# A change to a kernel

A Trainium2 kernel in raw Bass. Each change is traced through the code before it is run; then its result is given, and at the end why.

## The inputs

From the reference program:

~~~python
kernel_name = 'mk_prb_d1_jaxref_r8_7ed714'
~~~

The reference program's inputs, by name, type and shape:

~~~text
L0_attn_x: float32 [4, 512, 128]
L0_attn_nm_w1: float32 [128, 128]
L0_attn_nm_b1: float32 [128]
L0_attn_nm_w2: float32 [128, 128]
L0_attn_nm_b2: float32 [128]
L0_attn_q_w: float32 [128, 128]
L0_attn_q_b: float32 [128]
L0_attn_k_w: float32 [128, 128]
L0_attn_k_b: float32 [128]
L0_attn_v_w: float32 [128, 128]
L0_attn_v_b: float32 [128]
L0_ffn_gamma: float32 [128]
L0_ffn_beta: float32 [128]
L0_ffn_Wr: float32 [128, 8]
L0_ffn_br: float32 [8]
L0_ffn_W1: float32 [8, 128, 512]
L0_ffn_b1: float32 [8, 512]
L0_ffn_W2: float32 [8, 512, 128]
L0_ffn_b2: float32 [8, 128]
~~~

## The kernel

This version passes the check below. Parts that the changes do not touch are left out, as marked.

~~~python
import concourse.bass as bass
from concourse import mybir
from contextlib import ExitStack
def build(nc, x, nm_w1, nm_b1, nm_w2, nm_b2, q_w, q_b, k_w, k_b, v_w, v_b,
          gamma, beta, Wr, br, W1, b1, W2, b2, out):
    f32 = mybir.dt.float32
    i32 = mybir.dt.int32
    u32 = mybir.dt.uint32
    bf16 = mybir.dt.bfloat16
    f16 = mybir.dt.float16
    ALU = mybir.AluOpType
    ACT = mybir.ActivationFunctionType
    AX = mybir.AxisListType.X
    P = 128
    B, S, H = x.shape
    E, _, F = W1.shape
    K = 2
    N = B * S
    TB = S // P
    NT = N // P
    TK = NT * K
    FC = F // P
    HALF = 32
    WIN = P + 2 * HALF
    CH = WIN - P
    PADK = (TB + 1) * P
    EPS = 1e-5
    SCALE = float(H) ** -0.5
    NEG = -1e30
    ROW = H + 2
    G0, GD = H, H + 1
    NW = N * K // P
    NP = NW + E - 1
# ... lines 34 to 39 stand in the diff
    UG = 8
    CFIRST = 8
# ... lines 42 to 51 left out
    with ctx:
        def sb(name, shape, dt=f32):
            return ctx.enter_context(nc.sbuf_tensor(name, shape, dt))
        def sem(name):
            return ctx.enter_context(nc.semaphore(name))
        ident = sb("ident", [P, P])
# ... lines 58 to 65 stand in the diff
        iota_p = sb("iota_p", [P, 1])
        told_v = sb("told_v", [P, TK], f16)
        iota_s = sb("iota_s", [P, P, UG], f16)
        iota_j = sb("iota_j", [P, NP])
        iota_l = sb("iota_l", [P, NP])
# ... lines 71 to 73 left out
        w2_sb = sb("w2_sb", [H, H])
        wkqv = sb("wkqv", [H, 3, H])
        w2T = sb("w2T", [H, H])
# ... lines 77 to 85 stand in the diff
        cols = sb("cols", [P, NR])
        brows = sb("brows", [E * FC, P])
# ... lines 88 to 94 left out
        x_sb = sb("x_sb", [P, NT, H])
        xn = sb("xn", [P, NT, H])
        zrow = sb("zrow", [P, NT, ROW])
# ... lines 98 to 105 stand in the diff
        scaled = sb("scaled", [P, NT, E])
# ... lines 107 to 126 left out
        didx = sb("didx", [P, NW], i32)
        gidx = sb("gidx", [P, NW], i32)
        kth = sb("kth", [P, NW], i32)
        kthf = sb("kthf", [P, NW])
        didxp = sb("didxp", [P, WP])
# ... lines 132 to 160 left out
        xnT = tmp[:, 0:B * S].rearrange("p (b s) -> p b s", b=B)
# ... lines 162 to 174 left out
        bank = [ctx.enter_context(nc.psum_tensor(f"bank{i}", [P, 512], f32)) for i in range(8)]
        def tiles(i):
            return bank[i][:, :].rearrange("p (t c) -> p t c", t=TB)
# ... lines 178 to 187 stand in the diff
        told_ps = bank[4][:, 0:NW]
        bias_ps = bank[4][:, NW:NW + FC * NP].rearrange("p (c j) -> p c j", c=FC)
        s_ps = [[bank[i][:, :].rearrange("p (t c) -> p t c", t=2) for i in two] for two in ((0, 1), (2, 3))]
        pTa_ps, pTb_ps, pv_ps = tiles(7), tiles(6), tiles(5)
        h_ps = [tiles(i) for i in (0, 1, 2)]
        last_ps = [bank[i][:, 0:P] for i in (6, 7)]
        y_ps = [bank[i][:, 0:H] for i in (3, 5)]
        win_ps, c_ps = bank[4][:, 0:P], bank[4][:, P:P + H]
        x_in = [sem(f"x_in{b}") for b in range(B)]
        xg_in = [sem(f"xg_in{i}") for i in range(NW)]
        yk_in = [sem(f"yk_in{b}") for b in range(B)]
        w1c_in = [sem(f"w1c_in{i}") for i in range(4)]
        (gb_in, wr_in, br_in, rows_in, brows_in, b1e_in, b2_in, w1_in, w2_in, wkqv_in, vb_in, W2_in, z_out,
# ... lines 201 to 220 stand in the diff
            return slice(TB * b, TB * b + TB)
# ... lines 222 to 228 left out
        def _(sp):
# ... lines 230 to 259 left out
            for i, ts in enumerate(PARTS):
                sp.wait_ge(out_ok, i + 1)
                sp.dma_start(ot[:, ts, :], acc[:, ts, :]).then_inc(stored, 16)
            sp.wait_ge(stored, 16 * len(PARTS))
        @block.gpsimd
# ... lines 265 to 325 stand in the diff
                g.indirect_dma_start(ysel[:, :], bass.IndirectOffsetOnAxis(ap=pidx[:, j:j + 1], axis=0),
                                     ys[:, j, :], None, bounds_check=K * N - 1, oob_is_err=False).then_inc(y_out, 16)
        @block.vector
        def _(dve):
# ... lines 330 to 343 left out
            def norm_stats(b):
# ... lines 345 to 347 left out
                last.then_inc(stat, 1)
                dve.wait_ge(stat, 2 * b + 1)
                for t in range(TB * b, TB * b + TB):
# ... lines 351 to 395 stand in the diff
            last.then_inc(best_ok, 1)
            dve.wait_ge(best_ok, 1)
            v_.tensor_tensor(rel[:, :, :], best[:, :, :], best[:, :, 0:1].to_broadcast([P, NT, E]),
# ... lines 399 to 413 left out
            v_.tensor_reduce(esum[:, :], erel[:, :, :], AX, ALU.add).then_inc(esum_ok, 1)
            dve.wait_ge(esum_ok, 1)
            v_.reciprocal(zrow[:, :, G0], esum[:, :]).then_inc(esum_ok, 1)
# ... lines 417 to 425 stand in the diff
                ins.then_inc(place_step, 1)
                dve.wait_ge(place_step, steps[0])
# ... lines 428 to 438 left out
            then(v_.tensor_scalar(pos_r[:, :], pos[:, :], P - 1, None, ALU.bitwise_and))
            with nc.allow_low_precision("whole numbers below 128 are exact in float16"):
                v_.tensor_copy(wf[:, :], pos_w[:, :])
# ... lines 442 to 447 stand in the diff
                v_.tensor_tensor(told[:, :, :, :], in_win[:, :, :, :],
                                 told_v[:, :].rearrange("p (g u) -> p g u", u=UG).unsqueeze(2).to_broadcast(wide),
                                 ALU.mult).then_inc(told_ok, 1)
# ... lines 451 to 454 left out
            def maxima(b):
                for h in range(2):
                    dve.wait_ge(s_t, 2 * b + h + 1)
                    v_.tensor_reduce(nmax[:, b % 2, 2 * h:2 * h + 2], s_ps[b % 2][h][:, :, 0:WIN], AX, ALU.max,
# ... lines 459 to 466 stand in the diff
                v_.reciprocal(pinv[:, b % 2, :], psums[:, b % 2, :]).then_inc(pinv_ok, 1)
            def attended(b):
                dve.wait_ge(base_ok, 2 * b + 2)
                dve.wait_ge(pinv_ok, b + 1)
                dve.wait_ge(pv_t, b + 1)
                for i in range(TB):
# ... lines 473 to 517 stand in the diff
                                     count[:, 0:E - 1].unsqueeze(1).to_broadcast([P, NP, E - 1]), ALU.mult).then_inc(rows_step, 1)
                elif step == 1:
# ... lines 520 to 539 left out
                elif step == 7:
                    dve.wait_ge(rows_step, 7)
                    v_.tensor_reduce(seld[:, :], sel[:, :, :].rearrange("p e j -> p j e"), AX, ALU.add)
                    v_.tensor_tensor(under[:, :], under[:, :], over[:, :], ALU.add).then_inc(rows_step, 1)
                elif step == 8:
# ... lines 545 to 550 stand in the diff
                    dve.wait_ge(y_t, j - 3)
                for c in range(FC - 1):
                    last = v_.tensor_scalar(hT[:, j % 4, c, :], h_ps[j % 3][:, c, :], minb[:, c, j:j + 1],
                                            nmaxb[:, c, j:j + 1], ALU.add, ALU.max)
                last.then_inc(hT_ok, 1)
# ... lines 556 to 563 left out
            def constant_step(i):
                e, c = divmod(i, FC)
                if i == 0:
                    dve.wait_ge(W2_in, 16)
                    dve.wait_ge(b2_in, 16)
                    dve.wait_ge(rb1_ok, 1)
                else:
                    dve.wait_ge(csum_ok, i)
# ... lines 572 to 579 stand in the diff
                    relu_step(j + 2)
# ... lines 581 to 586 stand in the diff
                if j == CSTEPS + 2:
# ... lines 588 to 594 stand in the diff
                                                ALU.add).then_inc(c_ok, 1)
            dve.wait_ge(c_ok, NT)
# ... lines 597 to 602 left out
        def _(act):
            a_ = nc.scalar
            for i, src in enumerate((gamma, beta)):
                act.dma_start(rows[i:i + 1, :], src.unsqueeze(0)).then_inc(gb_in, 16)
            act.dma_start(wr_sb[:, :], Wr).then_inc(wr_in, 16)
# ... lines 608 to 626 stand in the diff
            def keys(b):
                act.wait_ge(k_t, b + 1)
                a_.activation(kT[:, b, HALF:HALF + S], k_ps[:, :], ACT.Identity, bias=kqb[:, 0:1]).then_inc(k_ok, 1)
            def queries(b):
                act.wait_ge(q_t, b + 1)
                a_.activation(qT[:, b, :], q_ps[:, :], ACT.Identity, bias=qbs[:, 0:1], scale=SCALE).then_inc(q_ok, 1)
            act.wait_ge(cols_t, 1)
            a_.activation(cols[:, 0:2], cols_ps[:, 0:2], ACT.Copy).then_inc(cols_ok, 1)
# ... lines 635 to 681 stand in the diff
                    for i in (2 * h, 2 * h + 1):
                        last = a_.activation(prob[:, b % 2, i, :], s_ps[b % 2][h][:, i % 2, 0:WIN], ACT.Exp,
                                             bias=nmax[:, b % 2, i:i + 1], accum_out=psums[:, b % 2, i:i + 1])
                    last.then_inc(prob_ok, 1)
            def probs_turned(b):
                act.wait_ge(pT_t, b + 1)
                a_.activation(pTa[:, :, :], pTa_ps, ACT.Copy).then_inc(pTa_ok, 1)
            def window_turned(w):
                act.wait_ge(win_t, w + 1)
                a_.activation(xgT[:, w, :], win_ps, ACT.Identity,
                              bias=cols[:, BE:BE + 1], scale=cols[:, GA:GA + 1]).then_inc(xgT_ok, 1)
            def relu_last(j):
# ... lines 694 to 697 left out
                act.wait_ge(g_ok, j + 1)
                a_.activation(hT[:, j % 4, FC - 1, :], hT[:, j % 4, FC - 1, :], ACT.Identity,
# ... lines 700 to 721 stand in the diff
                    known.update(zip(range(j, NP), experts_of(j, min(GR, NP - j), mybir.EngineType.Activation)))
                if j + LEAD < NW:
# ... lines 724 to 728 left out
                a_.activation(ys[:, j, :], y_ps[j % 2], ACT.Copy,
                              scale=gatep[:, bass.ds(j + E - 1 - known[j], 1)]).then_inc(ys_ok, 1)
# ... lines 731 to 733 left out
                              yt[:, TB * b + TB // 2:TB * b + TB, :, :]).then_inc(yk_in[b], 16)
# ... lines 735 to 762 stand in the diff
                pe.wait_ge(k_ok, b) if b >= 1 else pe.wait_ge(fold_ok, 1)
                t_.matmul(k_ps[:, :], fold[:, 0, :], h1T[:, b, HALF:HALF + S], start=True, stop=True).then_inc(k_t, 1)
            def queries(b):
                pe.wait_ge(q_ok, b) if b >= 1 else pe.wait_ge(rb1_ok, 1)
                t_.matmul(q_ps[:, :], fold[:, 1, :], h1T[:, b, HALF:HALF + S], start=True, stop=True).then_inc(q_t, 1)
            def values(b):
# ... lines 769 to 776 stand in the diff
                    if i == TB - 1:
                        last.then_inc(v_t, 1)
                if b == B - 1:
                    last.then_inc(v4_t, 1)
# ... lines 781 to 786 stand in the diff
                                     mask[:, i:i + 1, :].to_broadcast([P, NT - i, E]),
                                     start=False, stop=i == NT - 1, skip_group_check=True)
                last.then_inc(rank_t, 1)
# ... lines 790 to 797 left out
            def scores(b):
                if b == 0:
                    pe.wait_ge(fold_ok, 1)
                    pe.wait_ge(vb_ok, 1)
# ... lines 802 to 807 stand in the diff
                pe.wait_ge(q_ok, b + 1)
                for h in range(2):
                    for i in (2 * h, 2 * h + 1):
                        t_.matmul(s_ps[b % 2][h][:, i % 2, 0:WIN], qT[:, b, i * P:(i + 1) * P],
                                  kT[:, b, i * P:i * P + WIN], start=True, stop=False)
                        last = t_.matmul(s_ps[b % 2][h][:, i % 2, 0:WIN], identb[:, :], band[:, i, :], start=False, stop=True)
                    last.then_inc(s_t, 1)
            def turn_probs(b):
                pe.wait_ge(prob_ok, 2 * b + 2)
                if b >= 1:
# ... lines 818 to 824 stand in the diff
                    last = t_.transpose(pTb_ps[0:CH, i, :], prob[:, b % 2, i, P:WIN], ident[:, :])
                last.then_inc(pT_t, 1)
            def attend(b):
                pe.wait_ge(pTa_ok, b + 1)
# ... lines 829 to 834 stand in the diff
                last.then_inc(pv_t, 1)
            def pair_biases():
                pe.wait_ge(oh8_ok, 1)
                pe.wait_ge(b1e_in, 16)
                for c in range(FC):
                    last = t_.matmul(bias_ps[:, c, :], b1e[:, c * P:(c + 1) * P], oh8[:, :], start=True, stop=True)
                last.then_inc(bias_t, 1)
            def turn_window(w):
# ... lines 843 to 918 stand in the diff
                    known.update(zip(range(j, NP), experts_of(j, min(GR, NP - j), mybir.EngineType.PE)))
# ... lines 920 to 931 left out
            def second(j):
# ... lines 933 to 936 left out
                for c in range(FC):
                    last = t_.matmul(y_ps[j % 2], hT[:, j % 4, c, :],
                                     W2s[:, bass.ds(known[j], 1), c, :].rearrange("p o h -> p (o h)"),
# ... lines 940 to 950 stand in the diff
                if j + LEAD < NW:
                    turn_window(j + LEAD)
# ... lines 953 to 980 left out
~~~

## The check

Each version is built for the chip and then run in the instruction-level simulator with its race detector on. The run must end, and the outputs must be finite and agree with the reference within bounds. A version can fail by a data race, a semaphore race, a deadlock, NaN or inf, wrong values, a read of memory that it has not written, or a refusal by the build. The simulator fills memory that was never written with NaN and refuses most reads of bytes that still belong to an earlier tile.

## Change 1, to the kernel above

~~~diff
--- before.py
+++ after.py
@@ -34,6 +34,7 @@
     WP = NP + E - 1
     NOWHERE = float(1 << 20)
     WARMUP = 26
+    WARMER = 26
     MID = N * K // 2
     LEAD = 4
     GR = 8
@@ -58,8 +59,7 @@
         upper = sb("upper", [P, P], bf16)
         ones = sb("ones", [P, P], bf16)
         ones_f = sb("ones_f", [P, P])
-        expo = sb("expo", [P, 2, TB])
-        center = sb("center", [P, P])
+        expo = sb("expo", [P, NT])
         identb = sb("identb", [P, P], bf16)
         band = sb("band", [P, TB, WIN], bf16)
         iota_e = sb("iota_e", [P, E])
@@ -77,9 +77,9 @@
         fold = sb("fold", [H, 3, H])
         wr_sb = sb("wr_sb", [H, E])
         wg = sb("wg", [H, E])
-        wgc = sb("wgc", [H, E])
         br_bc = sb("br_bc", [P, E])
         vb_bc = sb("vb_bc", [P, H])
+        vb_sb = sb("vb_sb", [P, H])
         NR = 6
         GA, BE, NB1, NB2, QB, KB = range(NR)
         rows = sb("rows", [NR, H])
@@ -98,8 +98,10 @@
         acc = sb("acc", [P, NT, H])
         stats = sb("stats", [P, NT, 6])
         mv = sb("mv", [P, NT, 2])
-        var2 = sb("var2", [P, B, 2, TB])
-        root = sb("root", [P, B, 2, TB])
+        var = sb("var", [P, NT])
+        root = sb("root", [P, NT])
+        var2 = sb("var2", [P, NT])
+        root2 = sb("root2", [P, NT])
         nmr = sb("nmr", [P, NT])
         sdev = sb("sdev", [P, NT])
         r2 = sb("r2", [P, NT])
@@ -178,10 +180,10 @@
         cols_ps, brow_ps = bank[5][:, 0:NR], bank[5][:, 0:E * FC]
         w2T_ps = bank[7][:, 0:H]
         fold_ps = bank[0][:, 0:3 * H].rearrange("p (a c) -> p a c", a=3)
-        wgc_ps, sums_ps = bank[1][:, 0:E], bank[1][:, E:2 * E]
+        sums_ps = bank[4][:, NT * E:NT * E + E]
         kqb_ps, vb_ps = bank[1][:, 2 * E:2 * E + 2], bank[1][:, H:2 * H]
-        x_ps = [tiles(i) for i in (3, 2)]
-        xT_ps, h1_ps, k_ps, q_ps = tiles(3), bank[2], bank[7], bank[5]
+        xT_ps = [tiles(i) for i in (3, 6)]
+        h1_ps, k_ps, q_ps = bank[2], bank[7], bank[5]
         v_ps, v4_ps = [tiles(i) for i in (6, 5)], tiles(7)
         logit_ps = bank[4][:, 0:NT * E].rearrange("p (t e) -> p t e", e=E)
         rank_ps = bank[6][:, 0:(NT + 1) * E].rearrange("p (t e) -> p t e", e=E)
@@ -201,20 +203,20 @@
          y_out, stored,
          ) = [sem(n) for n in (
              "gb_in wr_in br_in rows_in brows_in b1e_in b2_in w1_in w2_in wkqv_in vb_in W2_in z_out y_out stored ").split()]
-        (ident_ok, const_step, consts, iotas, zeros_ok, warm_ok, stat, xn_dve, rows_step, var_ok, root_ok, post, r2_ok, xn_act, z_ok,
-         cols_t, cols_ok, wg_ok, wgc_t, wgc_ok, w2T_t, w2T_ok, brb_ok, fold_t, fold_ok, kqb_t, kqb_ok, vb_ok,
-         brow_t, rb1_ok, x_t, xT_ok, xn_t, xnT_ok, logit_t, scaled_ok, lg_ok, best_ok, idx_ok, rel_ok, erel_ok,
+        (ident_ok, const_step, consts, iotas, slots_ok, zeros_ok, warm_ok, stat, xn_dve, rows_step, var_ok, root_ok, post, r2_ok, xn_act, z_ok,
+         cols_t, cols_ok, wg_ok, w2T_t, w2T_ok, brb_ok, fold_t, fold_ok, kqb_t, kqb_ok, vb_ok,
+         brow_t, rb1_ok, xn_t, xnT_act, xnT_dve, logit_t, scaled_ok, lg_ok, best_ok, idx_ok, rel_ok, erel_ok,
          esum_ok, gate_ok, onehot, mask_ok, rank_t, place_step, told_ok, in_slot_ok, told_t, gidx_ok, ej_ok,
-         oh8_ok, pidx_ok, bias_t, bias_ok, h1_t, h1_ok, k_t, k_ok, q_t, q_ok, v_t, v_ok, v4_t, v4_ok, s_t,
+         oh8_ok, pidx_ok, bias_t, bias_ok, h1_t, h1_ok, k_t, k_ok, q_t, q_ok, v_t, v_dve, v_act, v4_t, v4_ok, s_t,
          nmax_ok, prob_ok, pT_t, pTa_ok, pTb_ok, pinv_ok, pv_t, base_ok, acc_ok, win_t, xgT_ok, gatep_ok, h_t,
-         hT_ok, g_ok, hl_ok, y_t, ys_ok, csum_ok, c_t, c_ok, ctot_ok, sum_ok, out_ok,
+         hT_ok, g_ok, hl_ok, y_t, ys_ok, csum_ok, c_t, c_ok, ctot_ok, vbb_ok, vadd_ok, sum_ok, out_ok,
          ) = [sem(n) for n in (
-             "ident_ok const_step consts iotas zeros_ok warm_ok stat xn_dve rows_step var_ok root_ok post r2_ok xn_act z_ok cols_t "
-             "cols_ok wg_ok wgc_t wgc_ok w2T_t w2T_ok brb_ok fold_t fold_ok kqb_t kqb_ok vb_ok brow_t rb1_ok x_t "
-             "xT_ok xn_t xnT_ok logit_t scaled_ok lg_ok best_ok idx_ok rel_ok erel_ok esum_ok gate_ok onehot "
+             "ident_ok const_step consts iotas slots_ok zeros_ok warm_ok stat xn_dve rows_step var_ok root_ok post r2_ok xn_act z_ok cols_t "
+             "cols_ok wg_ok w2T_t w2T_ok brb_ok fold_t fold_ok kqb_t kqb_ok vb_ok brow_t rb1_ok "
+             "xn_t xnT_act xnT_dve logit_t scaled_ok lg_ok best_ok idx_ok rel_ok erel_ok esum_ok gate_ok onehot "
              "mask_ok rank_t place_step told_ok in_slot_ok told_t gidx_ok ej_ok oh8_ok pidx_ok bias_t bias_ok h1_t "
-             "h1_ok k_t k_ok q_t q_ok v_t v_ok v4_t v4_ok s_t nmax_ok prob_ok pT_t pTa_ok pTb_ok pinv_ok pv_t "
-             "base_ok acc_ok win_t xgT_ok gatep_ok h_t hT_ok g_ok hl_ok y_t ys_ok csum_ok c_t c_ok ctot_ok sum_ok "
+             "h1_ok k_t k_ok q_t q_ok v_t v_dve v_act v4_t v4_ok s_t nmax_ok prob_ok pT_t pTa_ok pTb_ok pinv_ok pv_t "
+             "base_ok acc_ok win_t xgT_ok gatep_ok h_t hT_ok g_ok hl_ok y_t ys_ok csum_ok c_t c_ok ctot_ok vbb_ok vadd_ok sum_ok "
              "out_ok ").split()]
         block = ctx.enter_context(nc.Block())
         def of(b):
@@ -265,61 +267,68 @@
         def _(pool):
             g = nc.gpsimd
             g.memset(ident[:, :], 0.0)
-            g.memset(expo[:, :, :], -0.5).then_inc(const_step, 1)
+            g.memset(expo[:, :], -0.5).then_inc(const_step, 1)
             pool.wait_ge(const_step, 1)
             g.affine_select(out=ident[:, :], in_=ident[:, :], compare_op=ALU.not_equal, fill=1.0,
-                            base=0, pattern=[[-1, P]], channel_multiplier=1).then_inc(ident_ok, 1)
-            g.memset(center[:, :], -1.0 / P).then_inc(const_step, 1)
-            pool.wait_ge(const_step, 2)
-            g.affine_select(out=center[:, :], in_=center[:, :], compare_op=ALU.not_equal, fill=1.0 - 1.0 / P,
                             base=0, pattern=[[-1, P]], channel_multiplier=1).then_inc(ident_ok, 1)
             def numbers(to, pattern, per_row=0, base=0):
                 return g.iota(to, pattern=pattern, base=base, channel_multiplier=per_row,
                               allow_small_or_imprecise_dtypes=True)
+            g.memset(upper[:, :], 0.0).then_inc(const_step, 1)
+            g.memset(identb[:, :], 0.0).then_inc(const_step, 1)
             g.memset(band[:, :, :], 0.0).then_inc(const_step, 1)
+            pool.wait_ge(const_step, 2)
+            g.affine_select(out=upper[:, :], in_=upper[:, :], compare_op=ALU.is_ge, fill=1.0,
+                            base=0, pattern=[[-1, P]], channel_multiplier=1)
+            pool.wait_ge(const_step, 3)
+            g.affine_select(out=identb[:, :], in_=identb[:, :], compare_op=ALU.not_equal, fill=1.0,
+                            base=0, pattern=[[-1, P]], channel_multiplier=1).then_inc(consts, 1)
             numbers(iota_e[:, :], [[1, E]])
             numbers(iota_p[:, :], [[0, 1]], 1)
-            numbers(told_v[:, :], [[1, TK]], TK, -MID)
-            numbers(iota_s[:, :, :], [[1, P], [0, UG]]).then_inc(iotas, 1)
+            numbers(told_v[:, :], [[1, TK]], TK, -MID).then_inc(iotas, 1)
             def roots(b):
                 pool.wait_ge(var_ok, b + 1)
-                g.tensor_tensor(root[:, b, :, :], var2[:, b, :, :], expo[:, :, :], ALU.pow).then_inc(root_ok, 1)
+                g.tensor_tensor(root[:, of(b)], var[:, of(b)], expo[:, of(b)], ALU.pow).then_inc(root_ok, 1)
+            def reach(step):
+                if step == 0:
+                    pool.wait_ge(const_step, 4)
+                    g.affine_select(out=band[:, :, :], in_=band[:, :, :], compare_op=ALU.is_ge, fill=NEG,
+                                    base=0, pattern=[[0, TB], [1, WIN]], channel_multiplier=-1).then_inc(const_step, 1)
+                elif step == 1:
+                    pool.wait_ge(const_step, 5)
+                    g.affine_select(out=band[:, :, :], in_=band[:, :, :], compare_op=ALU.is_ge, fill=NEG,
+                                    base=2 * HALF, pattern=[[0, TB], [-1, WIN]], channel_multiplier=1).then_inc(const_step, 1)
+                else:
+                    pool.wait_ge(const_step, 6)
+                    g.memset(band[:, 0, 0:HALF], NEG)
+                    g.memset(band[:, TB - 1, HALF + P:WIN], NEG).then_inc(consts, 1)
+            reach(0)
             roots(0)
-            g.memset(upper[:, :], 0.0).then_inc(const_step, 1)
             roots(1)
-            pool.wait_ge(const_step, 4)
-            g.affine_select(out=upper[:, :], in_=upper[:, :], compare_op=ALU.is_ge, fill=1.0,
-                            base=0, pattern=[[-1, P]], channel_multiplier=1).then_inc(consts, 1)
             roots(2)
             roots(3)
+            pool.wait_ge(var_ok, B + 1)
+            g.tensor_tensor(root2[:, :], var2[:, :], expo[:, :], ALU.pow).then_inc(root_ok, 1)
+            reach(1)
+            reach(2)
+            numbers(iota_s[:, :, :], [[1, P], [0, UG]]).then_inc(slots_ok, 1)
+            numbers(iota_j[:, :], [[1, NP]])
+            numbers(iota_l[:, :], [[P, NP]], 1).then_inc(iotas, 1)
+            pool.wait_ge(r2_ok, 1)
+            pool.wait_ge(xn_act, 2)
+            pool.wait_ge(xn_dve, 2)
             for b in range(B):
-                pool.wait_ge(xn_dve, b) if b in (1, 2) else pool.wait_ge(xn_act, b // 2 + 1)
-                pool.wait_ge(r2_ok, b + 1)
                 for t in range(TB * b, TB * b + TB):
                     last = g.tensor_tensor(zrow[:, t, 0:H], xn[:, t, :], r2[:, t:t + 1].to_broadcast([P, H]), ALU.mult)
                 last.then_inc(z_ok, 1)
-            numbers(iota_j[:, :], [[1, NP]])
-            numbers(iota_l[:, :], [[P, NP]], 1)
-            g.memset(identb[:, :], 0.0).then_inc(const_step, 1)
-            pool.wait_ge(const_step, 5)
-            g.affine_select(out=identb[:, :], in_=identb[:, :], compare_op=ALU.not_equal, fill=1.0,
-                            base=0, pattern=[[-1, P]], channel_multiplier=1)
-            g.affine_select(out=band[:, :, :], in_=band[:, :, :], compare_op=ALU.is_ge, fill=NEG,
-                            base=0, pattern=[[0, TB], [1, WIN]], channel_multiplier=-1).then_inc(const_step, 1)
-            pool.wait_ge(const_step, 6)
-            g.affine_select(out=band[:, :, :], in_=band[:, :, :], compare_op=ALU.is_ge, fill=NEG,
-                            base=2 * HALF, pattern=[[0, TB], [-1, WIN]], channel_multiplier=1).then_inc(const_step, 1)
-            pool.wait_ge(const_step, 7)
-            g.memset(band[:, 0, 0:HALF], NEG)
-            g.memset(band[:, TB - 1, HALF + P:WIN], NEG).then_inc(consts, 1)
+            for i in range(2 * B):
+                ts = slice(TB // 2 * i, TB // 2 * i + TB // 2)
+                g.tensor_tensor(acc[:, ts, :], x_sb[:, ts, :], xn[:, ts, :], ALU.add).then_inc(base_ok, 1)
             pool.wait_ge(z_out, 16)
             pool.wait_ge(gidx_ok, 1)
             for i in range(NW):
                 g.indirect_dma_start(xg[:, i, :], None, zd[:, :],
                                      bass.IndirectOffsetOnAxis(ap=gidx[:, i:i + 1], axis=0)).then_inc(xg_in[i], 16)
-                if i < 2 * B:
-                    ts = slice(TB // 2 * i, TB // 2 * i + TB // 2)
-                    g.tensor_tensor(acc[:, ts, :], x_sb[:, ts, :], xn[:, ts, :], ALU.add).then_inc(base_ok, 1)
             pool.wait_ge(pidx_ok, 1)
             for j in range(NP):
                 pool.wait_ge(ys_ok, j + 1)
@@ -351,45 +360,45 @@
                     last = v_.bn_aggr(mv[:, t, :], stats[:, t, :])
                 last.then_inc(stat, 1)
                 dve.wait_ge(stat, 2 * b + 2)
-                v_.tensor_scalar(var2[:, b, 0, :], mv[:, of(b), 1], EPS, None, ALU.add)
-                v_.tensor_scalar(var2[:, b, 1, :], mv[:, of(b), 1], 1.0 + EPS, EPS * EPS, ALU.mult,
-                                 ALU.add).then_inc(var_ok, 1)
-            def norm_scales(b):
+                v_.tensor_scalar(var[:, of(b)], mv[:, of(b), 1], EPS, None, ALU.add).then_inc(var_ok, 1)
+            def center_scaled(b):
                 dve.wait_ge(root_ok, b + 1)
-                v_.scalar_tensor_tensor(nmr[:, of(b)], mv[:, of(b), 0], -1.0, root[:, b, 0, :], ALU.mult,
+                v_.scalar_tensor_tensor(nmr[:, of(b)], mv[:, of(b), 0], -1.0, root[:, of(b)], ALU.mult,
                                         ALU.mult).then_inc(post, 1)
-                v_.tensor_tensor(sdev[:, of(b)], var2[:, b, 0, :], root[:, b, 0, :], ALU.mult).then_inc(post, 1)
-                dve.wait_ge(post, 2 * b + 2)
-                v_.tensor_tensor(r2[:, of(b)], sdev[:, of(b)], root[:, b, 1, :], ALU.mult).then_inc(r2_ok, 1)
             def normed(b):
                 dve.wait_ge(root_ok, b + 1)
-                for i in range(TB):
-                    t = TB * b + i
-                    last = v_.tensor_scalar(xn[:, t, :], x_sb[:, t, :], mv[:, t, 0:1], root[:, b, 0, i:i + 1],
+                for t in range(TB * b, TB * b + TB):
+                    last = v_.tensor_scalar(xn[:, t, :], x_sb[:, t, :], mv[:, t, 0:1], root[:, t:t + 1],
                                             ALU.subtract, ALU.mult)
                 last.then_inc(xn_dve, 1)
+            def xn_turned(b):
+                dve.wait_ge(xn_t, b + 1)
+                v_.tensor_copy(xnT[:, b, :], xT_ps[b % 2].rearrange("p t c -> p (t c)")).then_inc(xnT_dve, 1)
             norm_stats(0)
             norm_stats(1)
-            norm_scales(0)
+            center_scaled(0)
             norm_stats(2)
-            norm_scales(1)
+            center_scaled(1)
             norm_stats(3)
-            norm_scales(2)
-            normed(1)
+            v_.tensor_scalar(var2[:, :], mv[:, :, 1], 1.0 + EPS, EPS * EPS, ALU.mult, ALU.add).then_inc(var_ok, 1)
             normed(2)
-            dve.wait_ge(root_ok, B)
+            normed(3)
+            v_.tensor_tensor(sdev[:, :], var[:, :], root[:, :], ALU.mult).then_inc(post, 1)
+            xn_turned(2)
+            dve.wait_ge(root_ok, B + 1)
+            dve.wait_ge(post, 3)
+            v_.tensor_tensor(r2[:, :], sdev[:, :], root2[:, :], ALU.mult).then_inc(r2_ok, 1)
+            xn_turned(3)
             dve.wait_ge(logit_t, 1)
             dve.wait_ge(br_in, 16)
-            dve.wait_ge(wgc_ok, 1)
             v_.tensor_tensor(br_bc[:, :], br_bc[:, :], sums_ps, ALU.add).then_inc(brb_ok, 1)
-            v_.tensor_tensor(scaled[:, :, :].rearrange("p (b t) e -> p b t e", b=B),
-                             logit_ps.rearrange("p (b t) e -> p b t e", b=B),
-                             root[:, :, 1, :].unsqueeze(3).to_broadcast([P, B, TB, E]), ALU.mult).then_inc(scaled_ok, 1)
+            dve.wait_ge(r2_ok, 1)
+            v_.tensor_tensor(scaled[:, :, :], logit_ps, r2[:, :].unsqueeze(2).to_broadcast([P, NT, E]),
+                             ALU.mult).then_inc(scaled_ok, 1)
             dve.wait_ge(brb_ok, 1)
             dve.wait_ge(scaled_ok, 1)
             v_.tensor_tensor(lg[:, :, :], scaled[:, :, :], br_bc[:, :].unsqueeze(1).to_broadcast([P, NT, E]),
                              ALU.add).then_inc(lg_ok, 1)
-            norm_scales(3)
             dve.wait_ge(lg_ok, 1)
             for t in range(NT):
                 last = v_.max(best[:, t, :], lg[:, t, :])
@@ -417,9 +426,6 @@
             dve.wait_ge(esum_ok, 2)
             v_.scalar_tensor_tensor(zrow[:, :, GD], erel[:, :, 1], -1.0, zrow[:, :, G0], ALU.add, ALU.mult)
             v_.scalar_tensor_tensor(gsum[:, :], erel[:, :, 1], 1.0, zrow[:, :, G0], ALU.add, ALU.mult).then_inc(gate_ok, 1)
-            dve.wait_ge(vb_in, 16)
-            dve.wait_ge(kqb_ok, 1)
-            v_.tensor_tensor(vb_bc[:, :], vb_bc[:, :], vb_ps, ALU.add).then_inc(vb_ok, 1)
             steps = [0]
             def then(ins):
                 steps[0] += 1
@@ -442,6 +448,7 @@
                 then(v_.tensor_copy(rf[:, :], pos_r[:, :]))
             with nc.allow_low_precision("whole numbers up to 2048 are exact in float16"):
                 wide = [P, TK // UG, NW, UG]
+                dve.wait_ge(slots_ok, 1)
                 then(v_.tensor_tensor(in_win[:, :, :, :], iota_s[:, 0:NW, :].unsqueeze(1).to_broadcast(wide),
                                       wf[:, :].rearrange("p (g u) -> p g u", u=UG).unsqueeze(2).to_broadcast(wide),
                                       ALU.is_equal))
@@ -459,8 +466,7 @@
                                      negate=True).then_inc(nmax_ok, 1)
             def take_values(b):
                 dve.wait_ge(v_t, b + 1)
-                v_.tensor_tensor(v[:, b, 0:TB, :], v_ps[b % 2], vb_bc[:, :].unsqueeze(1).to_broadcast([P, TB, H]),
-                                 ALU.add).then_inc(v_ok, 1)
+                v_.tensor_copy(v[:, b, 0:TB, :], v_ps[b % 2]).then_inc(v_dve, 1)
             def probs_turned(b):
                 dve.wait_ge(pT_t, b + 1)
                 v_.tensor_copy(pTb[0:CH, :, :], pTb_ps[0:CH, :, :]).then_inc(pTb_ok, 1)
@@ -473,45 +479,39 @@
                     last = v_.scalar_tensor_tensor(acc[:, TB * b + i, :], pv_ps[:, i, :], pinv[:, b % 2, i:i + 1],
                                                    acc[:, TB * b + i, :], ALU.mult, ALU.add)
                 last.then_inc(acc_ok, 1)
-            maxima(0)
-            dve.wait_ge(told_t, 1)
-            then(v_.tensor_scalar(didx[:, :], told_ps, float(MID), None, ALU.add))
-            v_.tensor_scalar(gidx[:, :], didx[:, :], 1, None, ALU.logical_shift_right).then_inc(gidx_ok, 1)
-            dve.wait_ge(vb_ok, 1)
-            take_values(0)
-            v_.tensor_copy(didxp[:, E - 1:E - 1 + NW], didx[:, :])
-            then(v_.tensor_scalar(kth[:, :], didx[:, :], 1, None, ALU.bitwise_and))
-            v_.tensor_copy(kthf[:, :], kth[:, :])
-            take_values(1)
-            maxima(1)
-            take_values(2)
             then(v_.tensor_copy(start_i[:, :], start[:, :]))
             then(v_.tensor_scalar(start_w[:, :], start_i[:, :], 7, None, ALU.logical_shift_right))
-            take_values(3)
             then(v_.tensor_tensor(first_j[:, :], start_w[:, :], iota_e[:, :], ALU.add))
-            dve.wait_ge(v4_t, 1)
-            v_.tensor_tensor(v[:, :, TB, :], v4_ps, vb_bc[:, :].unsqueeze(1).to_broadcast([P, B, H]),
-                             ALU.add).then_inc(v4_ok, 1)
-            dve.wait_ge(consts, 2)
+            dve.wait_ge(iotas, 2)
             then(v_.tensor_tensor(past[:, :, :], iota_j[:, :].unsqueeze(2).to_broadcast([P, NP, E - 1]),
                                   first_j[:, 1:E].unsqueeze(1).to_broadcast([P, NP, E - 1]), ALU.is_ge))
             then(v_.tensor_reduce(ej[:, :], past[:, :, :], AX, ALU.add))
             v_.scalar_tensor_tensor(ej_i[:, 0:NP], iota_j[0:1, :], float(1 - NW), ej[0:1, :], ALU.add,
                                     ALU.max).then_inc(ej_ok, 1)
             v_.tensor_scalar(oh8[:, :], ej[0:E, :], iota_p[0:E, 0:1], None, ALU.is_equal).then_inc(oh8_ok, 1)
+            maxima(0)
+            maxima(1)
+            dve.wait_ge(told_t, 1)
+            then(v_.tensor_scalar(didx[:, :], told_ps, float(MID), None, ALU.add))
+            v_.tensor_scalar(gidx[:, :], didx[:, :], 1, None, ALU.logical_shift_right).then_inc(gidx_ok, 1)
+            v_.tensor_copy(didxp[:, E - 1:E - 1 + NW], didx[:, :])
+            then(v_.tensor_scalar(kth[:, :], didx[:, :], 1, None, ALU.bitwise_and))
+            v_.tensor_copy(kthf[:, :], kth[:, :])
+            take_values(0)
+            take_values(2)
+            dve.wait_ge(v4_t, 1)
+            v_.tensor_copy(v[:, :, TB, :], v4_ps).then_inc(v4_ok, 1)
+            maxima(2)
             probs_turned(0)
-            maxima(2)
+            maxima(3)
+            attended(0)
+            probs_turned(1)
             dve.wait_ge(bias_t, 1)
             v_.tensor_scalar(minb[:, :, :], bias_ps[:, 0:FC - 1, :], 0.0, None, ALU.min)
             v_.tensor_copy(lastb[:, :], bias_ps[:, FC - 1, :])
             v_.tensor_scalar(nmaxb[:, :, :], bias_ps, 0.0, -1.0, ALU.max, ALU.mult).then_inc(bias_ok, 1)
-            attended(0)
-            probs_turned(1)
-            maxima(3)
             attended(1)
             probs_turned(2)
-            attended(2)
-            probs_turned(3)
             def pair_rows(step):
                 if step == 0:
                     v_.tensor_tensor(pastn[:, :, :], past[:, :, :],
@@ -545,6 +545,17 @@
                     dve.wait_ge(rows_step, 8)
                     v_.scalar_tensor_tensor(pidx[:, :], under[:, :], NOWHERE, seld[:, :], ALU.mult,
                                             ALU.add).then_inc(pidx_ok, 1)
+            def values_bias(step):
+                if step == 3:
+                    dve.wait_ge(vb_in, 16)
+                    v_.tensor_tensor(vb_bc[:, :], vb_bc[:, :], vb_sb[:, :], ALU.add).then_inc(vbb_ok, 1)
+                if step == 4:
+                    dve.wait_ge(vbb_ok, 1)
+                    dve.wait_ge(acc_ok, B)
+                if 4 <= step < 4 + B:
+                    ts = of(step - 4)
+                    v_.tensor_tensor(acc[:, ts, :], acc[:, ts, :], vb_bc[:, :].unsqueeze(1).to_broadcast([P, TB, H]),
+                                     ALU.add).then_inc(vadd_ok, 1)
             def relu_step(j):
                 dve.wait_ge(h_t, j + 1)
                 if j >= 4:
@@ -572,8 +583,10 @@
                 v_.scalar_tensor_tensor(csum[:, :], W2s[:, e, c, :], rb1[:, i:i + 1], csum[:, :], ALU.mult,
                                         ALU.add).then_inc(csum_ok, 1)
             relu_step(0)
+            attended(2)
+            probs_turned(3)
+            relu_step(1)
             attended(3)
-            relu_step(1)
             gate_step(0)
             for j in range(NP):
                 if j + 2 < NP:
@@ -581,6 +594,7 @@
                 if j % 4 == 1 and j // 4 * 4 + 4 < NW:
                     gate_step(j // 4 * 4 + 4)
                 pair_rows(j)
+                values_bias(j)
                 if CFIRST <= j < CSTEPS:
                     for i in range(E * FC * (j - CFIRST) // (CSTEPS - CFIRST), E * FC * (j - CFIRST + 1) // (CSTEPS - CFIRST)):
                         constant_step(i)
@@ -588,7 +602,7 @@
                     dve.wait_ge(c_t, 1)
                     v_.tensor_copy(c_tot[:, :], c_ps).then_inc(ctot_ok, 1)
                     dve.wait_ge(ctot_ok, 1)
-                    dve.wait_ge(acc_ok, B)
+                    dve.wait_ge(vadd_ok, B)
                 if CSTEPS + 2 <= j < CSTEPS + 2 + NT // 2:
                     for t in range(2 * (j - CSTEPS - 2), 2 * (j - CSTEPS - 1)):
                         v_.scalar_tensor_tensor(acc[:, t, :], c_tot[:, :], gsum[:, t:t + 1], acc[:, t, :], ALU.mult,
@@ -608,19 +622,15 @@
             act.dma_start(br_bc[:, :], br.partition_broadcast(P)).then_inc(br_in, 16)
             act.wait_ge(warm_ok, 1)
             a_.activation(warm[:, :], warm[:, :], ACT.Exp)
-            def x_turned(b):
-                act.wait_ge(x_t, b + 1)
-                a_.activation(xnT[:, b, :], x_ps[b % 2].rearrange("p t c -> p (t c)"), ACT.Copy).then_inc(xT_ok, 1)
             def normed(b):
-                act.wait_ge(post, 2 * b + 1)
-                for i in range(TB):
-                    t = TB * b + i
+                act.wait_ge(post, b + 1)
+                for t in range(TB * b, TB * b + TB):
                     last = a_.activation(xn[:, t, :], x_sb[:, t, :], ACT.Identity, bias=nmr[:, t:t + 1],
-                                         scale=root[:, b, 0, i:i + 1])
+                                         scale=root[:, t:t + 1])
                 last.then_inc(xn_act, 1)
             def xn_turned(b):
                 act.wait_ge(xn_t, b + 1)
-                a_.activation(xnT[:, b, :], xT_ps.rearrange("p t c -> p (t c)"), ACT.Copy).then_inc(xnT_ok, 1)
+                a_.activation(xnT[:, b, :], xT_ps[b % 2].rearrange("p t c -> p (t c)"), ACT.Copy).then_inc(xnT_act, 1)
             def hidden(b):
                 act.wait_ge(h1_t, b + 1)
                 a_.activation(h1T[:, b, HALF:HALF + S], h1_ps[:, :], ACT.Relu, bias=cols[:, NB1:NB1 + 1]).then_inc(h1_ok, 1)
@@ -635,47 +645,43 @@
             act.wait_ge(wr_in, 16)
             act.wait_ge(cols_ok, 1)
             a_.activation(wg[:, :], wr_sb[:, :], ACT.Copy, scale=cols[:, GA:GA + 1]).then_inc(wg_ok, 1)
-            x_turned(0)
-            act.wait_ge(wgc_t, 1)
-            a_.activation(wgc[:, :], wgc_ps, ACT.Copy).then_inc(wgc_ok, 1)
-            x_turned(1)
             normed(0)
-            x_turned(2)
-            x_turned(3)
-            xn_turned(0)
+            act.wait_ge(w2T_t, 1)
+            a_.activation(w2T[:, :], w2T_ps, ACT.Copy).then_inc(w2T_ok, 1)
             act.wait_ge(cols_t, 2)
             a_.activation(cols[:, 2:NR], cols_ps[:, 2:NR], ACT.Copy).then_inc(cols_ok, 1)
-            act.wait_ge(w2T_t, 1)
-            a_.activation(w2T[:, :], w2T_ps, ACT.Copy).then_inc(w2T_ok, 1)
+            xn_turned(0)
+            normed(1)
+            act.wait_ge(fold_t, 1)
+            a_.activation(fold[:, :, :], fold_ps, ACT.Copy).then_inc(fold_ok, 1)
             act.wait_ge(zeros_ok, 2)
             act.wait_ge(cols_ok, 2)
             hidden(0)
-            act.wait_ge(fold_t, 1)
-            a_.activation(fold[:, :, :], fold_ps, ACT.Copy).then_inc(fold_ok, 1)
             xn_turned(1)
             act.wait_ge(kqb_t, 1)
             a_.activation(kqb[:, 0:1], kqb_ps[:, 0:1], ACT.Identity, bias=cols[:, KB:KB + 1])
             a_.activation(kqb[:, 1:2], kqb_ps[:, 1:2], ACT.Identity, bias=cols[:, QB:QB + 1]).then_inc(kqb_ok, 1)
-            normed(3)
             act.wait_ge(kqb_ok, 1)
             a_.activation(qbs[:, :], kqb[:, 1:2], ACT.Copy, scale=SCALE).then_inc(kqb_ok, 1)
-            hidden(1)
-            xn_turned(2)
+            a_.activation(vb_sb[:, :], vb_ps, ACT.Copy).then_inc(vb_ok, 1)
             act.wait_ge(brow_t, 1)
             a_.activation(rb1[:, :], brow_ps, ACT.Relu).then_inc(rb1_ok, 1)
+            hidden(1)
             act.wait_ge(kqb_ok, 2)
             keys(0)
+            queries(0)
+            hidden(2)
+            keys(1)
+            queries(1)
             act.wait_ge(rel_ok, 1)
             a_.activation(erel[:, :, :], rel[:, :, :], ACT.Exp).then_inc(erel_ok, 1)
-            queries(0)
-            hidden(2)
-            xn_turned(3)
-            keys(1)
-            queries(1)
             hidden(3)
             for b in (2, 3):
                 keys(b)
                 queries(b)
+            def take_values(b):
+                act.wait_ge(v_t, b + 1)
+                a_.activation(v[:, b, 0:TB, :], v_ps[b % 2], ACT.Copy).then_inc(v_act, 1)
             def exps(b):
                 for h in range(2):
                     act.wait_ge(nmax_ok, 2 * b + h + 1)
@@ -700,22 +706,24 @@
                               bias=nmaxb[:, FC - 1, j:j + 1]).then_inc(hl_ok, 1)
             exps(0)
             exps(1)
+            take_values(1)
+            take_values(3)
             probs_turned(0)
             act.wait_ge(pinv_ok, 1)
             exps(2)
+            probs_turned(1)
             window_turned(0)
-            probs_turned(1)
             act.wait_ge(pinv_ok, 2)
+            exps(3)
             window_turned(1)
-            exps(3)
+            probs_turned(2)
             window_turned(2)
-            probs_turned(2)
-            window_turned(3)
-            probs_turned(3)
             known = {}
             act.wait_ge(ej_ok, 1)
             act.wait_ge(bias_ok, 1)
             relu_last(0)
+            window_turned(3)
+            probs_turned(3)
             relu_last(1)
             for j in range(NP):
                 if j % GR == 0:
@@ -735,28 +743,27 @@
         @block.tensor
         def _(pe):
             t_ = nc.tensor
-            def turn_x(b):
-                pe.wait_ge(x_in[b], 16)
+            def turned(b):
+                return (xnT_act, b + 1) if b < 2 else (xnT_dve, b - 1)
+            def turn_xn(b):
+                pe.wait_ge(xn_act, b + 1) if b < 2 else pe.wait_ge(xn_dve, b - 1)
                 if b >= 2:
-                    pe.wait_ge(xT_ok, b - 1)
+                    pe.wait_ge(xnT_act, b - 1)
                 for i in range(TB):
-                    last = t_.transpose(x_ps[b % 2][:, i, :], x_sb[:, TB * b + i, :], ident[:, :])
-                last.then_inc(x_t, 1)
+                    last = t_.transpose(xT_ps[b % 2][:, i, :], xn[:, TB * b + i, :], ident[:, :])
+                last.then_inc(xn_t, 1)
             def logits(b):
-                pe.wait_ge(xT_ok, b + 1)
+                pe.wait_ge(*turned(b))
+                if b == 0:
+                    pe.wait_ge(wg_ok, 1)
                 for i in range(TB):
-                    last = t_.matmul(logit_ps[:, TB * b + i, :], xnT[:, b, i * P:(i + 1) * P], wgc[:, :], start=True, stop=True)
+                    last = t_.matmul(logit_ps[:, TB * b + i, :], xnT[:, b, i * P:(i + 1) * P], wg[:, :], start=True, stop=True)
                 if b == B - 1:
                     last.then_inc(logit_t, 1)
-            def turn_xn(b):
-                pe.wait_ge(xn_dve, b) if b in (1, 2) else pe.wait_ge(xn_act, b // 2 + 1)
-                pe.wait_ge(xnT_ok, b) if b >= 1 else pe.wait_ge(xT_ok, B - 1)
-                for i in range(TB):
-                    last = t_.transpose(xT_ps[:, i, :], xn[:, TB * b + i, :], ident[:, :])
-                last.then_inc(xn_t, 1)
             def hidden(b):
-                pe.wait_ge(xnT_ok, b + 1)
-                pe.wait_ge(h1_ok, b) if b >= 1 else pe.wait_ge(xT_ok, B)
+                pe.wait_ge(*turned(b))
+                if b >= 1:
+                    pe.wait_ge(h1_ok, b)
                 t_.matmul(h1_ps[:, :], w1_sb[:, :], xnT[:, b, :], start=True, stop=True).then_inc(h1_t, 1)
             def keys(b):
                 pe.wait_ge(h1_ok, b + 1)
@@ -769,8 +776,10 @@
                 if b == 0:
                     pe.wait_ge(k_ok, B)
                     pe.wait_ge(q_ok, B)
-                if b >= 2:
-                    pe.wait_ge(v_ok, b - 1)
+                if b == 2:
+                    pe.wait_ge(v_dve, 1)
+                if b == 3:
+                    pe.wait_ge(v_act, 1)
                 for i in range(TB + 1):
                     last = t_.matmul(v_ps[b % 2][:, i, :] if i < TB else v4_ps[:, b, :], h1T[:, b, i * P:(i + 1) * P],
                                      fold[:, 2, :], start=True, stop=True)
@@ -781,6 +790,7 @@
             def ranks():
                 pe.wait_ge(mask_ok, 1)
                 pe.wait_ge(consts, 1)
+                pe.wait_ge(xnT_dve, 2)
                 t_.matmul(rank_ps, upper[:, :], mask[:, :, :], start=True, stop=False, skip_group_check=True)
                 for i in range(NT):
                     last = t_.matmul(rank_ps[:, i + 1:NT + 1, :], ones[:, :],
@@ -802,6 +812,7 @@
                     pe.wait_ge(consts, 2)
                 if b == 1:
                     pe.wait_ge(h1_ok, B)
+                    pe.wait_ge(xnT_dve, 1)
                 if b >= 2:
                     pe.wait_ge(prob_ok, 2 * b - 2)
                 pe.wait_ge(k_ok, b + 1)
@@ -818,7 +829,7 @@
                     pe.wait_ge(pTa_ok, b)
                     pe.wait_ge(pTb_ok, b)
                 else:
-                    pe.wait_ge(v_ok, B)
+                    pe.wait_ge(v_dve, 2)
                     pe.wait_ge(v4_ok, 1)
                 for i in range(TB):
                     t_.transpose(pTa_ps[:, i, :], prob[:, b % 2, i, 0:P], ident[:, :])
@@ -829,6 +840,8 @@
                 pe.wait_ge(pTb_ok, b + 1)
                 if b >= 1:
                     pe.wait_ge(acc_ok, b)
+                else:
+                    pe.wait_ge(v_act, 2)
                 for i in range(TB):
                     t_.matmul(pv_ps[:, i, :], pTa[:, i, :], v[:, b, i, :], start=True, stop=False)
                     last = t_.matmul(pv_ps[:, i, :], pTb[:, i, :], v[:, b, i + 1, :], start=False, stop=True)
@@ -843,76 +856,69 @@
                 pe.wait_ge(xg_in[w], 16)
                 pe.wait_ge(xgT_ok, w) if w >= 1 else pe.wait_ge(bias_ok, 1)
                 t_.transpose(win_ps, xg[:, w, 0:H], ident[:, :]).then_inc(win_t, 1)
+            def keep_warm(n):
+                for _ in range(n):
+                    t_.matmul(bank[4][:, 0:P], ones[:, :], ones[:, :], start=True, stop=True)
             pe.wait_ge(warm_ok, 2)
-            for _ in range(WARMUP):
-                t_.matmul(bank[4][:, 0:P], ones[:, :], ones[:, :], start=True, stop=True)
-            pe.wait_ge(ident_ok, 2)
+            keep_warm(WARMUP)
+            pe.wait_ge(ident_ok, 1)
             pe.wait_ge(gb_in, 32)
             t_.transpose(cols_ps[:, 0:2], rows[0:2, :], ident[0:2, 0:2]).then_inc(cols_t, 1)
-            turn_x(0)
-            turn_x(1)
+            keep_warm(WARMER)
             pe.wait_ge(wg_ok, 1)
             t_.matmul(sums_ps, cols[:, BE:BE + 1].to_broadcast([H, P]), wr_sb[:, :], start=True, stop=True)
-            t_.matmul(wgc_ps, center[:, :], wg[:, :], start=True, stop=True).then_inc(wgc_t, 1)
-            turn_x(2)
-            pe.wait_ge(wgc_ok, 1)
-            logits(0)
-            turn_x(3)
-            logits(1)
-            turn_xn(0)
-            logits(2)
-            logits(3)
+            pe.wait_ge(w2_in, 16)
+            t_.transpose(w2T_ps, w2_sb[:, :], ident[:, :]).then_inc(w2T_t, 1)
             pe.wait_ge(rows_in, 64)
             t_.transpose(cols_ps, rows[:, :], ident[0:NR, 0:NR]).then_inc(cols_t, 1)
-            pe.wait_ge(w2_in, 16)
-            t_.transpose(w2T_ps, w2_sb[:, :], ident[:, :]).then_inc(w2T_t, 1)
-            pe.wait_ge(w1_in, 16)
-            hidden(0)
+            turn_xn(0)
             pe.wait_ge(w2T_ok, 1)
             pe.wait_ge(wkqv_in, 48)
             t_.matmul(fold_ps, w2T[:, :], wkqv[:, :, :], start=True, stop=True).then_inc(fold_t, 1)
-            turn_xn(1)
             pe.wait_ge(cols_ok, 2)
-            pe.wait_ge(brb_ok, 1)
             for i in range(2):
                 t_.matmul(kqb_ps[:, i:i + 1], wkqv[:, i, :], cols[:, NB2:NB2 + 1], start=True, stop=True)
             t_.matmul(vb_ps, cols[:, NB2:NB2 + 1].to_broadcast([H, P]), wkqv[:, 2, :],
                       start=True, stop=True).then_inc(kqb_t, 1)
             pe.wait_ge(brows_in, 16)
             t_.transpose(brow_ps, brows[:, :], ident[0:E * FC, 0:E * FC]).then_inc(brow_t, 1)
+            logits(0)
+            turn_xn(1)
+            pe.wait_ge(w1_in, 16)
+            hidden(0)
+            turn_xn(2)
+            turn_xn(3)
+            logits(1)
             hidden(1)
-            turn_xn(2)
+            logits(2)
+            logits(3)
             keys(0)
             queries(0)
             hidden(2)
-            ranks()
-            turn_xn(3)
             keys(1)
             queries(1)
             hidden(3)
             keys(2)
             queries(2)
+            ranks()
             scores(0)
             keys(3)
             queries(3)
+            scores(1)
             tell_places()
-            scores(1)
             for b in range(B):
                 values(b)
-            pair_biases()
+            scores(2)
             turn_probs(0)
-            scores(2)
+            scores(3)
             attend(0)
             turn_probs(1)
+            pair_biases()
             turn_window(0)
-            scores(3)
+            attend(1)
             turn_window(1)
-            attend(1)
+            turn_probs(2)
             turn_window(2)
-            turn_probs(2)
-            attend(2)
-            turn_window(3)
-            turn_probs(3)
             known = {}
             def first(j):
                 if j % GR == 0:
@@ -940,11 +946,12 @@
                                      start=c == 0, stop=c == FC - 1)
                 last.then_inc(y_t, 1)
             pe.wait_ge(ej_ok, 1)
-            pe.wait_ge(pTa_ok, B)
-            pe.wait_ge(pTb_ok, B)
             first(0)
-            attend(B - 1)
+            attend(2)
+            turn_window(3)
+            turn_probs(3)
             first(1)
+            attend(3)
             pe.wait_ge(W2_in, 16)
             pe.wait_ge(acc_ok, B)
             for j in range(NP):
~~~

### Trace

Step 1, the hunks in order.
- Constants: WARMER = 26 is added.
- SBUF: expo becomes [P, NT]; center and wgc go; vb_sb, var, root2 are added; root and var2 become [P, NT].
- PSUM: sums_ps moves to bank 4; xT_ps becomes banks 3 and 6; x_ps and wgc_ps go.
- Semaphores: slots_ok, xnT_act, xnT_dve, v_dve, v_act, vbb_ok, vadd_ok come in; x_t, xT_ok, xnT_ok, wgc_t, wgc_ok, v_ok go.
- GpSimd: masks built earlier, band in three reach steps, root2, zrow and acc before the gathers.
- DVE: var and roots per b, normed(2) and normed(3), xn_turned(2) and (3), scaled by r2, take_values without bias, ej/oh8 moved before the didx read, values_bias(j), attended(2) and probs_turned(3) after relu_step(0).
- ACT: xn_turned(0) and (1), vb_sb, take_values(1) and (3), window_turned(3) and probs_turned(3) after relu_last(0).
- PE: turn_x gone, new order, `pe.wait_ge(pTa_ok, B)` and `pe.wait_ge(pTb_ok, B)` removed before first(0); attend(2), turn_window(3), turn_probs(3) follow first(0).

Step 2, GpSimd constants. const_step goes 1 (expo), 2 (upper), 3 (identb), 4 (band). The affine_selects wait for 2 and 3, reach(0) for 4, reach(1) for 5, reach(2) for 6. consts reaches 1 behind identb, with upper's select ahead of it in the queue, and 2 after the last band memset. iota_s has slots_ok; iota_j and iota_l have `dve.wait_ge(iotas, 2)`. Each new reader has a producer before it.

Step 3, statistics. var_ok reaches 4 through norm_stats and 5 through var2. Pool waits for b + 1 and then B + 1. post: center_scaled gives 1 and 2, sdev gives 3, and the DVE waits for 3 and root_ok 5 before r2. ACT normed(0) and normed(1) wait for post 1 and 2. zrow waits for r2_ok, xn_act 2 and xn_dve 2. The values hold: logits are xn·wg, then r2 scales them and sums_ps adds the beta part.

Step 4, banks 3 and 6 for xT. turn_xn(0) and (1) use banks 3 and 6; (2) waits for xnT_act 1 and (3) for xnT_act 2. ranks (bank 6) waits for xnT_dve 2, and scores(1) (banks 2 and 3) for h1_ok 4 and xnT_dve 1. Covered.

Step 5, bank 4. With NT = 16 and E = 8 (sizes inferred from the [P, 512] tiles and oh8), logits take columns 0:128 and sums 128:136. WARMER matmuls precede the sums matmul. A start clears bits and not data, so sums survive the logits. The DVE reads both after logit_t. Does pair_biases write bank 4 before didx reads told_ps there, now that oh8_ok comes earlier? PE reaches pair_biases after turn_probs(0), which waits for v_dve 2; take_values(0) and (2) follow the didx instruction, whose `then` waits for completion. No overlap.

Step 6, banks 5, 7, 0, 1. The second cols transpose comes after wg_ok, which implies the first copy is done. brow_ps follows cols_ok 2, and q_ps follows rb1_ok. Keys follow fold_ok, which follows w2T_ok. scores(0) waits for fold_ok and vb_ok, now the last ACT read of bank 1. pv_ps (bank 5) gains `pe.wait_ge(v_act, 2)`; v_ps[0] and v4_ps are covered by v_dve 2 and v4_ok before turn_probs(0).

Step 7, value bias. Moving the bias out of v is sound because normalised probabilities sum to one. vb_sb is written by ACT before vb_ok, PE waits on vb_ok before scores(0), and the DVE has waited on s_t long before step 3. The adds wait for acc_ok 4, and the constant adds for vadd_ok 4.

Step 8, the removed waits. The decisive banks are `last_ps = [bank[i][:, 0:P] for i in (6, 7)]` against `pTa_ps, pTb_ps, pv_ps = tiles(7), tiles(6), tiles(5)`. The body of first is partly left out, so its exact write line is unseen. The DVE reads h_ps only for `range(FC - 1)`, and relu_last handles chunk FC - 1, which leaves last_ps for that chunk. The before version waited for all four pTa and pTb copies ahead of first(0).

Step 9, first(0) by hand. PE order is now turn_probs(2), turn_window(2), wait ej_ok 1, first(0), attend(2). turn_probs(2) writes banks 7 and 6; the DVE's probs_turned(2) reads bank 6 and ACT's probs_turned(2) reads bank 7. What has PE waited for? pTa_ok 2 and pTb_ok 2 in turn_probs(2), and xgT_ok 2 in turn_window(2). ACT's window_turned(1) stands before its probs_turned(2). ej_ok was given far earlier on the DVE. Even a wait in first for its own window would need only xgT_ok 1. The wait for pTa_ok 3 and pTb_ok 3 is in attend(2), after first(0). So first(0)'s last chunk, whichever of banks 6 and 7 it takes, overwrites columns 0:128 of transposed probabilities that nothing shows to have been copied. The PSUM page of the Trainium skill says TensorE writing while VectorE or ScalarE accesses the same bank and quadrant is a collision, and PE's in-order writes do not hold it back for another engine's read.

Step 10, the neighbours. turn_probs(3) waits for prob_ok 8, pTa_ok 3 and pTb_ok 3, none of which follows relu_last(0) on ACT. It therefore can overwrite first(0)'s last chunk before ACT reads it. first(1) comes directly after turn_probs(3), ahead of attend(3), so its last chunk lands on pTa or pTb of b = 3, while ACT's probs_turned(3) still sits behind relu_last(0) and window_turned(3). The main chunks are different: bank 0 is safe for first(0) by prob_ok 6 in turn_probs(2).

Step 11, deadlock. DVE relu_step(0) waits for first(0), which depends on nothing later on the DVE. attend(2) needs acc_ok 2 and pTb_ok 3, both issued before relu_step(0). attend(3) needs acc_ok 3 from attended(2), ahead of relu_step(1). ACT's window_turned(3) needs turn_window(3), whose wait is xgT_ok 3, already issued. No cycle shows.

Step 12, weighing. The early stages, the numerics and the waits on banks 0 to 5 hold. The tail has lost the only printed waits that separated last_ps from the transposed probabilities, in three places, and the first met is first(0) against the copies of b = 2. A hidden wait in first is the one remaining escape. The forecast is an unordered access pair on PSUM bank 6 or 7, reported by the race detector.

Verdict before the run: it fails with a data race (chance of passing: 14 in 100).

### Result

The version failed with a data race.

~~~text
PsumBankConflict: PSUM bank conflict (core 0): PE WRITE(bank6) and the earlier DVE READ(bank6) both use PSUM bank 6, partitions 0-31, and nothing orders them: the earlier instruction is DVE instruction #162 and engine PE is only synchronized with DVE instructions through #157.
Prior Instruction I-970 : DVE TensorCopy wait:S[pT_t]>=3 out=[dt.float32@pTb_set:[[512, 64], [1, 512]]] in=[dt.float32@bank6_set:[[512, 64], [1, 512]]]  update:S[pTb_ok]++1
Current Instruction I-2625 :  PE Matmult out=[dt.float32@bank6_set:[[512, 128], [1, 128]]] in=[dt.float32@xgT_set:[[4096, 128], [1, 128]], dt.float32@w1c_set+384:[[2048, 128], [1, 128]]] start_tensor_calc=True stop_tensor_calc=True tile_size=(128, 128) tile_position=(0, 0)  update:S[h_t]++1
~~~

## Trying a fix

Step 9 found this: the PE Matmult into bank6 is first(0)'s last chunk, and DVE TensorCopy #162, giving pTb_ok 3, is unawaited (PE knows only #157). Step 10 found the same slip at turn_probs(3) and first(1). Waits are needed at all three places.

~~~diff
--- before.py
+++ after.py
@@ -947,8 +947,13 @@
                 last.then_inc(y_t, 1)
             pe.wait_ge(ej_ok, 1)
+            pe.wait_ge(pTa_ok, 3)
+            pe.wait_ge(pTb_ok, 3)
             first(0)
             attend(2)
             turn_window(3)
+            pe.wait_ge(hl_ok, 1)
             turn_probs(3)
+            pe.wait_ge(pTa_ok, B)
+            pe.wait_ge(pTb_ok, B)
             first(1)
             attend(3)
~~~

Both copies of b = 2 now precede first(0), relu_last(0) precedes turn_probs(3), and both copies of b = 3 precede first(1). Each awaited increment stands on ACT or DVE ahead of anything that needs a later PE instruction, so no cycle shows. The left-out start of relu_last likely waits only for h_t and reads last_ps there. The main risk is a second fault later in the tail, which the first run never reached. Chance of passing: 85 in 100.

The patched version passed the check.

The pass confirms that the reported conflict is closed and that the added waits bring no deadlock. By the code, `pe.wait_ge(pTb_ok, 3)` before `first(0)` is the line that orders the reported pair. The patched version was not run on a chip. No run tested the `hl_ok` hunk or the waits before `first(1)` alone. The patch cures the fault, but also holds back the main chunks on banks 0 and 1, which do not need these waits. Moving `attend(3)` above `first(1)` would supply its two waits. What starts `relu_last` stayed a guess at left-out lines.

## Why change 1 failed

Before the change, `pe.wait_ge(pTa_ok, B)` and `pe.wait_ge(pTb_ok, B)` stood before `first(0)` and protected banks 6 and 7. The deciding rule is in the Trainium skill's PSUM page: two engines on one bank and quadrant must be ordered. That page says the chip does not arbitrate such a clash but reports an error and readers mostly get wrong data, so a run on the chip would end with that error, and its results could be wrong, whenever the two overlap.

The trace in hindsight. The forecast was right. Step 9 decided it: pTb_ok 2 waited for, pTb_ok 3 needed. The bank of the last chunk rested on a left-out line of `first`; the message settles it as bank 6. Step 10's further faults were not run: `turn_probs(3)` overwriting `first(0)`'s last chunk on bank 6, and `first(1)`, likely on bank 7, against the copy for b = 3. The patched version has waits against both: `pe.wait_ge(hl_ok, 1)` precedes `turn_probs(3)`, and `pe.wait_ge(pTa_ok, B)` and `pe.wait_ge(pTb_ok, B)` precede `first(1)`. Step 11's finding of no cycle in the failing version was not tested by a run, since the conflict stopped it; the patched version, with the same order of stages and more waits, ran to its end.

To carry over. When a PE stage is moved ahead of waits that drained PSUM banks, list every bank it writes, last-chunk aliases included, and compare the count of the last instruction that reads it with the highest count PE is already ordered after, by its own wait or through another engine's.
